# Convolutional gated mixing, linear recurrence and softmax-routed experts over image rows

A Trainium2 kernel in raw Bass, and a series of changes to it. Each change is traced through the code, then its result is given.

The kernel walks 28 pairs of image rows in a software pipeline: `body(it, q)` works on up to six steps at once, from `it` to `it - 5`, with buffers chosen by the parity `q`, and `drive` unrolls six steps, loops over the middle and unrolls the tail. Sync loads the rows into `xa`, `xb` and `xc` and stores `ostage`; the tensor engine forms the products in eight PSUM banks; the scalar engine applies Tanh, Relu, Square and Exp; the vector engine and Pool do the elementwise work, the hi/lo splits (the scalar engine writes some of the high parts) and the powers. A setup, most of it before the pipeline, loads and transforms the weights, zeroes padding on Pool through the `fills` list, and derives the recurrence constants from `logs`. Every ordering between engines is an explicit semaphore, with `after` turning a step number into a count and skipping steps that do not exist.

## The inputs

The reference program's inputs, by name, type and shape:

~~~text
x: float32 [8, 64, 56, 56]
L0_tok_W1: float32 [576, 64]
L0_tok_b1: float32 [64]
L0_tok_W2: float32 [64, 576]
L0_tok_b2: float32 [576]
L0_tok_W3: float32 [576, 64]
L0_tok_b3: float32 [64]
L0_attn_nu_log: float32 [128]
L0_attn_theta_log: float32 [128]
L0_attn_gamma_log: float32 [128]
L0_attn_B_re: float32 [128, 64]
L0_attn_B_im: float32 [128, 64]
L0_attn_C_re: float32 [64, 128]
L0_attn_C_im: float32 [64, 128]
L0_attn_D: float32 [64, 64]
L0_ffn_Wr: float32 [64, 8]
L0_ffn_br: float32 [8]
L0_ffn_W1: float32 [8, 64, 64]
L0_ffn_b1: float32 [8, 64]
L0_ffn_g1: float32 [8, 64]
L0_ffn_be1: float32 [8, 64]
L0_ffn_m1: float32 [8, 64]
L0_ffn_v1: float32 [8, 64]
L0_ffn_W2: float32 [8, 64, 64]
L0_ffn_b2: float32 [8, 64]
L0_ffn_g2: float32 [8, 64]
L0_ffn_be2: float32 [8, 64]
L0_ffn_m2: float32 [8, 64]
L0_ffn_v2: float32 [8, 64]
L0_ffn_Wo: float32 [8, 64, 64]
L0_ffn_bo: float32 [8, 64]
~~~

## The kernel

This version passes the check below. Parts that the changes do not touch are left out, as marked.

~~~python
from contextlib import ExitStack
import concourse.bass as bass
from concourse import mybir
F32 = mybir.dt.float32
F32R = mybir.dt.float32r
I32 = mybir.dt.int32
ALU = mybir.AluOpType
ACT = mybir.ActivationFunctionType
AX_X = mybir.AxisListType.X
NB, C, HH, WW = 8, 64, 56, 56
PAIRS = HH // 2
TOK = NB * WW
TAPS = 9
NS = 128
T = 4
J = WW // T
BJ = NB * J
CH = 2 * J
NE = 8
NQ = NE // 2
LN_EPS = 1e-5
BN_EPS = 1e-3
FULL = 6
LAST = 5
GBANKS = 4
TURN_BACK_AT = 1
FILLS = 20
S_TILES = [("s", k) for k in range(9)]
L_TILES = [("l1", 0), ("l1", 1)]
# ... lines 30 to 33 left out
G_TILES = S_TILES + L_TILES
NG = len(G_TILES)
LAG = {"s": 1, "l1": 4, "l2": 4}
PER = {"s": 9, "l1": 8, "l2": 8}
CONST_AT = {"ident": (128, 0, 128), "center": (128, 128, 128), "emask": (32, 256, 8), "ehalf": (32, 264, 128),
            "pmask": (32, 392, 2), "dup8": (8, 394, 32)}
CONST_COLUMNS = 426
def valid(step):
    return not isinstance(step, int) or 0 <= step < PAIRS
def g_bank(parity, idx):
    return (NG * parity + idx) % GBANKS
# ... lines 45 to 54 left out
def drive(eng, body, before=None):
    for it in range(FULL):
        if before and it in before:
            before[it]()
        body(it, it % 2)
    with eng.Fori(0, (PAIRS - FULL) // 2) as i:
        for k in range(2):
            body(2 * i + (FULL + k), (FULL + k) % 2)
    for it in range(PAIRS, PAIRS + LAST + 1):
        body(it, it % 2)
def after(eng, sem, step, per=1, n=None):
    if valid(step):
        eng.wait_ge(sem, per * step + (per if n is None else n))
def middle(ap, axis, n):
    v = ap.unsqueeze(axis)
    shape = list(v.shape)
    shape[axis] = n
    return v.broadcast_to(shape)
def build(nc, d, out):
    with ExitStack() as ctx:
        def sb(name, shape, dt=F32):
            return ctx.enter_context(nc.sbuf_tensor(name, shape, dt))
        def sem(name):
            return ctx.enter_context(nc.semaphore(name))
        bank = [ctx.enter_context(nc.psum_tensor(f"bank{i}", [128, 512], F32)) for i in range(8)]
        B_HO, B_FY, B_T, B_M = 4, 5, 6, 7
        consts = sb("consts", [128, CONST_COLUMNS])
        def constant(name):
            rows, at, columns = CONST_AT[name]
            return consts[0:rows, at:at + columns]
# ... lines 85 to 140 left out
        w_rt = sb("w_rt", [128, 16])
        br_row = sb("br_row", [1, 2, NE])
        ones_row = sb("ones_row", [1, 128])
        halfpow = sb("halfpow", [112, 8])
# ... lines 145 to 150 left out
        h1s = sb("h1s", [128, 2, 2, TOK], F32R)
        gate = sb("gate", [128, 4, TOK])
        gated = sb("gated", [128, 4, TOK])
        h = sb("h", [128, 2, TOK])
# ... lines 155 to 174 left out
        lrec = sb("lrec", [WW, 2])
        wfull = sb("wfull", [WW, 16])
        wtok = sb("wtok", [128, 32])
        wmask = sb("wmask", [32, 8, WW], F32R)
        wts = sb("wts", [32, WW])
        csts = sb("csts", [128, WW])
        h2c = sb("h2c", [128, TOK])
        wbs = sb("wbs", [128, 8, WW])
        z1 = sb("z1", [128, 4, TOK])
        z2 = sb("z2", [128, 4, TOK])
        fin = sb("fin", [128, TOK])
        ostage = sb("ostage", [BJ, 2, 2, T * C])
        (consts_in, tok_in, ssm_in, ffn_in, logs_in, pads_zeroed, gate_assembled, tok_high, tok_weights, exps_ready, angles_ready, trig_ready, g_ready,
         win_turned, ct_turned, ct_ready, lag_made, ssm_weights, bnvar_ready, bnpow_ready,
         pcol_made, adiag_ready, arow_made, c2m_ready, cst_made, ffn_weights, dve_chain, x_split, xlo_ready,
         h1hi_ready, h1s_ready, wfull_ready, whi_ready, csts_ready, h2c_ready) = [sem(n) for n in (
             "consts_in", "tok_in", "ssm_in", "ffn_in", "logs_in", "pads_zeroed", "gate_assembled", "tok_high", "tok_weights", "exps_ready", "angles_ready", "trig_ready",
             "g_ready", "win_turned", "ct_turned", "ct_ready", "lag_made", "ssm_weights",
             "bnvar_ready", "bnpow_ready", "pcol_made", "adiag_ready", "arow_made", "c2m_ready", "cst_made", "ffn_weights", "dve_chain",
             "x_split", "xlo_ready", "h1hi_ready", "h1s_ready", "wfull_ready", "whi_ready", "csts_ready", "h2c_ready")]
        x_in = [sem("x_in0"), sem("x_in1")]
        stored = [sem("stored0"), sem("stored1")]
        (conv_done, h1_ready, s_done, gate_ready, gated_ready, mix_part, h_ready,
         ft_done, sq_ready, ssum_ready, var_ready, rstd_ready, xnt_ready, bt_done, xn_ready,
         u_done, m_ready, uin_ready, carry_a, carry_b, carry_ready, z_ready, n_ready, st_ready, y_done, h2_ready,
         fsum_ready, rt_done, lmax_ready, lsub_ready, lexp_ready, lsum_ready, lrec_ready, wtok_ready, wt_done, wmask_ready,
         wts_ready, wb_done, wbs_ready, l1_done, z1_ready, l2_done, z2_ready, l3_part, fin_ready,
         ot_done, out_ready) = [sem(n) for n in (
             "conv_done", "h1_ready", "s_done", "gate_ready", "gated_ready", "mix_part", "h_ready",
# ... lines 204 to 215 left out
        xn_ready = [xn_ready, sem("xn_ready2")]
        xhi_ready = [sem("xhi_ready"), sem("xhi_ready2")]
        x_rows = d["x"].rearrange("b c (p q) w -> q p c b w", q=2)
        o_rows = out.rearrange("b (p q j t) c -> q p b j (t c)", q=2, j=J, t=T)
        w1v = d["L0_tok_W1"].rearrange("(c ki kj) n -> c ki kj n", ki=3, kj=3)
        w3v = d["L0_tok_W3"].rearrange("(c ki kj) n -> c ki kj n", ki=3, kj=3)
        halves = (slice(0, 64), slice(64, 128))
        other = (halves[1], halves[0])
        def gate_input(k, r):
            if k < 6:
                return xa[:, r, :, k // 2:k // 2 + WW]
            return xc[:, k - 6, r] if k < 8 else xb[:, r]
        loads = {"consts": 1, "tok": 20, "logs": 3, "ssm": 0, "ffn": 0}
        def twice(src, axis=0):
            return middle(src, axis, 2)
        block = ctx.enter_context(nc.Block())
        def x_arrived(eng, s, q):
            eng.wait_ge(x_in[q], 64 * s + (128 - 64 * q))
        @block.sync
        def _(sp):
            def load_x(s, q):
                if not valid(s):
                    return
                if not (isinstance(s, int) and s < 2):
                    after(sp, conv_done, s - 2)
                    after(sp, gated_ready, s - 2, 9)
                below = xz_view() if isinstance(s, int) and s == PAIRS - 1 else x_rows[0][s + 1]
                above = xz_view() if isinstance(s, int) and s == 0 else x_rows[1][s - 1]
                for half in range(2):
                    sp.dma_start(xa[halves[half], q, :, 1:WW + 1], x_rows[half][s]).then_inc(x_in[q], 16)
                    sp.dma_start(xb[halves[half], q, :, 0:WW - 1], (below, above)[half][:, :, 1:WW]).then_inc(x_in[q], 16)
                for par, row in ((0, above), (1, below)):
                    sp.dma_start(xc[0:64, par, q, :, 1:WW], row[:, :, 0:WW - 1]).then_inc(x_in[q], 16)
                    sp.dma_start(xc[64:128, par, q], row).then_inc(x_in[q], 16)
            def xz_view():
                return d["zeros"].rearrange("c (b w) -> c b w", b=NB)
            def ld(group, dst, src):
                loads[group] += 1
                sp.dma_start(dst, src).then_inc({"ssm": ssm_in, "ffn": ffn_in}[group], 16)
            for k, n in enumerate(("nu_log", "theta_log", "gamma_log")):
                sp.dma_start(logs[:, k:k + 1], d[f"L0_attn_{n}"].rearrange("(c k) -> c k", k=1)).then_inc(logs_in, 16)
            for k, n in enumerate(("re", "im")):
                ld("ssm", c_raw[:, k, :], d[f"L0_attn_C_{n}"])
                ld("ssm", b_raw[:, k], twice(d[f"L0_attn_B_{n}"], 1))
            ld("ssm", d_raw[:], twice(d["L0_attn_D"], 1))
            for s in range(2):
                load_x(s, s)
            for k, n in enumerate(("b1", "m1", "be1", "b2", "m2", "be2", "g1", "g2", "v1", "v2")):
                ld("ffn", praw[NQ * k:NQ * k + NQ, :], d[f"L0_ffn_{n}"].rearrange("(q e) h -> q (e h)", e=2))
            for hf in halves:
                ld("ffn", w_l1[hf, :].rearrange("p (e h) -> p e h", e=NE), d["L0_ffn_W1"].rearrange("e d h -> d e h"))
            ld("ffn", wr_raw[:], twice(d["L0_ffn_Wr"]))
            w2v = d["L0_ffn_W2"].rearrange("(q e) h k -> e h q k", e=2)
            for e in range(2):
                ld("ffn", w_l2[halves[e], :, halves[e]], w2v[e])
            ld("ffn", w_l3[:], d["L0_ffn_Wo"].rearrange("(q e) h k -> (e h) q k", e=2))
            ld("ffn", bo_raw[:], d["L0_ffn_bo"])
            ld("ffn", br_row[:], twice(d["L0_ffn_br"].rearrange("(o e) -> o e", o=1), 1))
            def store(s, q):
                if valid(s):
                    after(sp, out_ready, s)
                    for par in range(2):
                        sp.dma_start(o_rows[par][s], ostage[:, q, par, :]).then_inc(stored[q], 16)
            def body_io(it, q):
                s = it + 1
                if not isinstance(s, int) or s >= 2:
                    load_x(s, (q + 1) % 2)
                store(it - 5, (q + 1) % 2)
            for it in range(FULL):
                body_io(it, it % 2)
            with sp.Fori(0, (PAIRS - FULL) // 2 - 1) as i:
                for k in range(2):
                    body_io(2 * i + (FULL + k), (FULL + k) % 2)
            for it in range(PAIRS - 2, PAIRS + LAST + 1):
                body_io(it, it % 2)
            for q in range(2):
                sp.wait_ge(stored[q], 16 * PAIRS)
        @block.gpsimd
        def _(pool):
            fills = [(xa[:, :, :, 0:1], 0.0), (xa[:, :, :, WW + 1:WW + 2], 0.0), (xb[:, :, :, WW - 1:WW], 0.0),
                     (xc[0:64, :, :, :, 0:1], 0.0), (w_conv[0:64, 3, 0:64], 0.0), (w_conv[64:128, 3, 64:128], 0.0),
                     (w_mixB[0:64, 0:64], 0.0), (w_mixB[64:128, 64:128], 0.0), (w_gateB[0:64, 0:64], 0.0),
                     (w_gateB[64:128, 64:128], 0.0), (w_l2[0:64, :, 64:128], 0.0), (ones_row[:], 1.0), (onesq[:], 1.0),
                     (w_l2[64:128, :, 0:64], 0.0), (c2m[:], 0.0), (wtok[:], 0.0), (w_rt[:], 0.0),
                     (u[:], 0.0), (halfpow[:], -0.5), (bnhalf[:], -0.5)]
            assert len(fills) == FILLS
            for k, (tile, value) in enumerate(fills):
                nc.gpsimd.memset(tile, value).then_inc(pads_zeroed, 1)
                pool.wait_ge(pads_zeroed, k + 1)
            pool.wait_ge(tok_in, 16 * loads["tok"])
            nc.gpsimd.tensor_scalar(w_mixB[:], w_mixB[:], 0.5, None, ALU.mult).then_inc(tok_weights, 1)
            nc.gpsimd.tensor_scalar(w_mixA[:], w_mixA[:], 0.5, None, ALU.mult).then_inc(tok_weights, 1)
            pool.wait_ge(tok_high, 1)
            nc.gpsimd.tensor_tensor(w_conv_lo[:], w_conv[:, 0:3], w_conv_hi[:].bitcast(F32), ALU.subtract)\
                .then_inc(tok_weights, 1)
            nc.gpsimd.tensor_tensor(w_gate_lo[:], w_gate[:], w_gate_hi[:].bitcast(F32), ALU.subtract)\
                .then_inc(tok_weights, 1)
            def batch_norms():
                pool.wait_ge(bnvar_ready, 1)
                nc.gpsimd.tensor_tensor(acol[:].rearrange("p a q -> p (a q)"),
                                        acol[:].rearrange("p a q -> p (a q)"), bnhalf[:], ALU.pow).then_inc(bnpow_ready, 1)
            def body(it, q):
                c, b, y, dd = it, it - 2, it - 3, it - 4
                if valid(b):
                    after(pool, var_ready[0], b)
                    after(pool, xnt_ready[0], b - 1)
                    nc.gpsimd.tensor_tensor(rstd[:, 0, :], varr[:, 0, :], halfpow[:], ALU.pow).then_inc(rstd_ready[0], 1)
                if valid(c):
                    after(pool, x_split, c)
                    nc.gpsimd.tensor_tensor(xa_lo[:], xa[:, q], xa_hi[:].bitcast(F32), ALU.subtract).then_inc(xlo_ready, 1)
                if valid(y):
                    after(pool, var_ready[1], y)
                    after(pool, xnt_ready[1], y - 1)
                    nc.gpsimd.tensor_tensor(rstd[:, 1, :], varr[:, 1, :], halfpow[:], ALU.pow).then_inc(rstd_ready[1], 1)
                if valid(b):
                    after(pool, m_ready, b, 2)
                    after(pool, z_ready, b - 1)
                    nc.gpsimd.tensor_tensor(u[:, 0:NB, 1:], m_cos[:, 0:NB], m_sin[:, NB:], ALU.add).then_inc(uin_ready, 1)
                    nc.gpsimd.tensor_tensor(u[:, NB:, 1:], m_cos[:, NB:], m_sin[:, 0:NB], ALU.subtract).then_inc(uin_ready, 1)
                    after(pool, n_ready, b, 2)
                    after(pool, y_done, b - 1)
                    nc.gpsimd.tensor_tensor(xst[:, 0:NB], n_cos[:, 0:NB], n_sin[:, NB:], ALU.subtract).then_inc(st_ready, 1)
                    nc.gpsimd.tensor_tensor(xst[:, NB:], n_cos[:, NB:], n_sin[:, 0:NB], ALU.add).then_inc(st_ready, 1)
                if valid(dd):
                    after(pool, csts_ready, dd)
                    after(pool, h2_ready, dd)
                    after(pool, fin_ready, dd - 1)
                    nc.gpsimd.tensor_tensor(h2c[:].rearrange("p (b w) -> p b w", b=NB),
                                            h2[:, q, :].rearrange("p (b w) -> p b w", b=NB), middle(csts[:], 1, NB),
                                            ALU.add).then_inc(h2c_ready, 1)
            drive(pool, body, {3: batch_norms})
        @block.scalar
        def _(act):
            tok_loads = []
            def ld(dst, src):
                tok_loads.append(act.dma_start(dst, src).then_inc(tok_in, 16))
            act.dma_start(consts[:], d["consts"]).then_inc(consts_in, 16)
            ld(w2raw[:], twice(d["L0_tok_W2"]))
            ld(b2raw[:], twice(d["L0_tok_b2"].rearrange("(c k) -> c k", k=TAPS)))
            ld(b1col[:], twice(d["L0_tok_b1"].rearrange("(c k) -> c k", k=1)))
            ld(b3col[:], twice(d["L0_tok_b3"].rearrange("(c k) -> c k", k=1)))
            for half, col, ki in ((0, 0, 1), (0, 1, 0), (1, 0, 2), (1, 1, 1)):
                ld(w_conv[halves[half], 0:3, halves[col]], w1v[:, ki])
                ld(w_mixA[:, 0:6].rearrange("p (kj k) n -> p k kj n", k=2)[halves[half], col], w3v[:, ki])
            for par, ki in ((0, 0), (1, 2)):
                ld(w_convC[:, par], w1v[:, ki, 0:2].rearrange("c kj n -> kj c n"))
                ld(w_mixA[:, 6 + par], w3v[:, ki, 0:2].rearrange("c kj n -> kj c n"))
                ld(w_conv[other[par], 3, halves[par]], w1v[:, ki, 2])
                ld(w_mixB[other[par], halves[par]], w3v[:, ki, 2])
            assert len(tok_loads) == loads["tok"]
            act.wait_ge(angles_ready, 1)
            nc.scalar.activation(trig[:], ang[:, 3, :], ACT.Sin).then_inc(trig_ready, 1)
            act.wait_ge(pads_zeroed, FILLS)
            act.wait_ge(tok_in, 16 * loads["tok"])
            w2t = w2raw[:].rearrange("p (c ki kj) -> p ki kj c", ki=3, kj=3)
            b2t = b2raw[:].rearrange("p (ki kj) -> p ki kj", ki=3)
            wg = w_gate[:, 0:6].rearrange("p (kj k) n -> p k kj n", k=2)
            b2o = b2col[:, 0:6].rearrange("p (kj k) -> p k kj", k=2)
            for par, col, ki in ((0, 0, 1), (0, 1, 2), (1, 0, 0), (1, 1, 1)):
                nc.scalar.copy(wg[:, par, :, halves[col]], w2t[:, ki])
                nc.scalar.activation(b2o[halves[col], par], b2t[halves[col], ki], ACT.Copy, scale=0.5)
            for par, ki in ((0, 0), (1, 2)):
                for kj in range(2):
                    nc.scalar.copy(w_gate[:, 6 + par, halves[kj]], w2t[:, ki, kj])
                    nc.scalar.activation(b2col[halves[kj], 6 + par:7 + par], b2t[halves[kj], ki, kj:kj + 1], ACT.Copy,
                                         scale=0.5)
                nc.scalar.activation(b2col[other[par], 8:9], b2t[other[par], ki, 2:3], ACT.Copy, scale=0.5)
                nc.scalar.copy(w_gateB[halves[par], other[par]], w2t[halves[par], ki, 2]).then_inc(gate_assembled, 1)
            act.wait_ge(gate_assembled, 2)
            nc.scalar.copy(w_conv_hi[:], w_conv[:, 0:3])
            nc.scalar.copy(w_gate_hi[:], w_gate[:]).then_inc(tok_high, 1)
            def square(ln, s, q):
                if valid(s):
                    after(act, ft_done[ln], s)
                    after(act, ssum_ready[ln], s - 1)
                    nc.scalar.activation(sq[:, ln, :], bank[B_T][0:BJ, :], ACT.Square).then_inc(sq_ready[ln], 1)
            def turned_back(ln, s, q, dst):
                if valid(s):
                    after(act, bt_done[ln], s)
                    for par in range(2):
                        v = bank[B_M][halves[par], 0:TOK].rearrange("p (t g) -> p g t", t=T)
                        nc.scalar.copy(dst[halves[par], q, par, :].rearrange("p (g t) -> p g t", t=T), v)\
                            .then_inc(xhi_ready[ln], 1)
            def body(it, q):
                c, a, b, y, dd, f = it, it - 1, it - 2, it - 3, it - 4, it - 5
                r = (q + 1) % 2
                def tanh(k):
                    if valid(a):
                        after(act, s_done, a, 9, k + 1)
                        after(act, gated_ready, a if k >= 4 else a - 1, 9, k - 3 if k >= 4 else k + 6)
                        g = bank[g_bank(q, k)][:, 0:TOK]
                        nc.scalar.activation(gate[:, k % 4, :], g, ACT.Tanh, bias=b2col[:, k:k + 1], scale=0.5)\
                            .then_inc(gate_ready, 1)
                tanh(0)
                tanh(1)
                if valid(dd):
                    after(act, lsub_ready, dd)
                    after(act, lsum_ready, dd - 1)
                    nc.scalar.activation(lexp[:], lsub[:], ACT.Exp).then_inc(lexp_ready, 1)
                square(0, b, q)
                tanh(2)
                tanh(3)
                if valid(f):
                    after(act, ot_done, f)
                    if valid(f - 2):
                        act.wait_ge(stored[r], 32 * (((f - 2) if isinstance(f, int) else f - 2) // 2) + 32) \
                            if isinstance(f, int) else act.wait_ge(stored[r], 16 * (f - 2) + (32 if r == 0 else 16))
                    nc.scalar.copy(ostage[:, r].rearrange("p q (t c) -> p t q c", t=T),
                                   bank[B_FY][0:BJ, :].rearrange("p (t q c) -> p t q c", t=T, q=2)).then_inc(out_ready, 1)
                tanh(4)
                if valid(dd):
                    after(act, wb_done, dd)
                    after(act, z2_ready, dd - 1, 8)
                    nc.scalar.copy(wbs[:], bank[B_M][:, 0:TOK].rearrange("p (q x) -> p q x", q=8)).then_inc(wbs_ready, 1)
                    after(act, h2c_ready, dd - 1)
                    nc.scalar.copy(csts[:], bank[B_M][:, TOK:TOK + WW]).then_inc(csts_ready, 1)
                tanh(5)
                tanh(6)
# ... lines 434 to 439 left out
                if valid(c):
                    after(act, conv_done, c)
                    after(act, s_done, c - 2, 9)
                    for par in range(2):
                        nc.scalar.activation(h1s[halves[par], q, par, :], bank[B_FY][halves[par], 0:TOK], ACT.Relu,
                                             bias=b1col[halves[par], 0:1]).then_inc(h1hi_ready, 1)
                    nc.scalar.activation(h1[:, q, :], bank[B_FY][:, 0:TOK], ACT.Relu, bias=b1col[:, 0:1]).then_inc(h1_ready, 1)
                if valid(a):
                    after(act, mix_part, a, 9)
                    after(act, h2_ready, a - 2)
                    nc.scalar.activation(h[:, r, :], bank[B_HO][:, 0:TOK], ACT.Identity, bias=b3col[:, 0:1]).then_inc(h_ready, 1)
                for k in range(8):
                    if k == TURN_BACK_AT + 2 and valid(y):
                        after(act, l1_done, y - 2, 8)
                        turned_back(1, y, r, xn2)
                    if valid(dd):
                        after(act, l1_done, dd, 8, k + 1)
                        after(act, l2_done, dd if k >= 4 else dd - 1, 8, k - 3 if k >= 4 else k + 5)
                        g = bank[g_bank(q, G_TILES.index(("l1", k)))][:, 0:TOK]
                        nc.scalar.activation(z1[:, k % 4, :], g, ACT.Relu, bias=c1col[:, k // 2:k // 2 + 1])\
                            .then_inc(z1_ready, 1)
            drive(act, body, {4: lambda: act.wait_ge(ffn_weights, 1)})
        @block.vector
        def _(dve):
            chain = [0]
            def link(ins):
                chain[0] += 1
                ins.then_inc(dve_chain, 1)
                dve.wait_ge(dve_chain, chain[0])
            V = nc.vector
            def exp_of(dst, x, width):
                n, p, sc = small[:, 0:width], small[:, 8:8 + width], small_i[:, 0:width]
                red = small[:, 16:16 + width]
                link(V.tensor_scalar(n, x, 1.4426950408889634, MAGIC, ALU.mult, ALU.add))
                link(V.tensor_scalar(n, n, MAGIC, None, ALU.subtract))
                link(V.tensor_scalar(n, n, -126.0, 127.0, ALU.max, ALU.min))
                link(V.scalar_tensor_tensor(red, n, -0.693145751953125, x, ALU.mult, ALU.add))
                link(V.scalar_tensor_tensor(red, n, -1.4286068203094172e-06, red, ALU.mult, ALU.add))
                link(V.tensor_scalar(p, red, 1.0 / 5040.0, None, ALU.mult))
                for f in (720.0, 120.0, 24.0, 6.0, 2.0, 1.0):
                    link(V.scalar_tensor_tensor(p, p, 1.0 / f, red, ALU.add, ALU.mult))
                link(V.tensor_scalar(p, p, 1.0, None, ALU.add))
                link(V.tensor_scalar(sc, n, 127.0, 8388608.0, ALU.add, ALU.mult))
                link(V.tensor_tensor(dst, p, sc.bitcast(F32), ALU.mult))
            TWO_PI_HI, TWO_PI_LO, MAGIC = 6.28125, 0.0019353071795864769, 12582912.0
            dve.wait_ge(logs_in, 16 * loads["logs"])
            exp_of(exps[:], logs[:], 3)
            V.tensor_copy(ang[:, 0, 0:1], exps[:, 1:2])
            link(V.tensor_scalar(ang[:, 0, 1:2], exps[:, 1:2], 1.5707963267948966, None, ALU.add))
            link(V.tensor_scalar(ang[:, 1, :], ang[:, 0, :], 0.15915494309189535, MAGIC, ALU.mult, ALU.add))
            link(V.tensor_scalar(ang[:, 1, :], ang[:, 1, :], MAGIC, None, ALU.subtract))
            link(V.scalar_tensor_tensor(ang[:, 2, :], ang[:, 1, :], -TWO_PI_HI, ang[:, 0, :], ALU.mult, ALU.add))
            link(V.scalar_tensor_tensor(ang[:, 3, :], ang[:, 1, :], -TWO_PI_LO, ang[:, 2, :], ALU.mult, ALU.add))
            V.tensor_scalar(ang[:, 3, :], ang[:, 3, :], 3.1415925, -3.1415925, ALU.min, ALU.max).then_inc(angles_ready, 1)
            V.tensor_scalar(small[:, 24:25], exps[:, 0:1], -1.0, None, ALU.mult)
            link(V.tensor_scalar(small[:, 25:26], exps[:, 0:1], -float(T), None, ALU.mult))
            exp_of(mags[:], small[:, 24:26], 2)
            dve.wait_ge(ssm_in, 16 * loads["ssm"])
            dve.wait_ge(pads_zeroed, FILLS)
            dve.wait_ge(trig_ready, 1)
            def first_term(at, x, s, w):
                return V.tensor_scalar(powers[:, 0:x.shape[1], at:at + w], x, s[0], None, ALU.mult)
            def second_term(dst, at, x, s, w):
                V.scalar_tensor_tensor(dst[:, 0], x[:, 1], s[2], powers[:, 0, at:at + w], ALU.mult, ALU.add)
                ins = V.scalar_tensor_tensor(dst[:, 1], x[:, 0], s[1], powers[:, 1, at:at + w], ALU.mult, ALU.add)
                if dst.shape[1] == 3:
                    ins = V.scalar_tensor_tensor(dst[:, 2], x[:, 0], s[2], powers[:, 2, at:at + w], ALU.mult, ALU.add)
                return ins
            def column(numbers, k):
                return [numbers[:, c, k:k + 1] for c in range(3)]
            V.memset(lam[:, 0, 0:1], 1.0)
# ... lines 511 to 514 left out
            for first, m in ((lam[:, :, 1:2], mags[:, 0:1]), (stepper[:, :, 0:1], 1.0)):
                V.tensor_scalar(first[:, 0], trig[:, 1:2], m, None, ALU.mult)
                V.tensor_scalar(first[:, 1], trig[:, 0:1], m, None, ALU.mult)
                ins = V.tensor_scalar(first[:, 2], trig[:, 0:1], m, -1.0, ALU.mult, ALU.mult)
            link(ins)
            dv = decay[:].rearrange("p (g c) -> p g c", c=CH + 1)
            V.tensor_scalar(dv[:, :, 1:], dv[:, :, 1:], mags[:, 1:2], None, ALU.add)
            V.tensor_scalar(g_in[:, 0], b_raw[:].rearrange("p k a c -> p k (a c)"), exps[:, 2:3], None, ALU.mult)
            for m in range(1, 8):
                s, n = column(stepper, m - 1), 1 << max(m - 3, 0)
# ... lines 525 to 536 left out
                if m >= 3:
                    for c, other_c, si in ((0, 1, s[2]), (1, 0, s[1])):
                        dst = rot[:, c, 1 + n:1 + n + w]
                        ins = V.scalar_tensor_tensor(dst, rot[:, other_c, 1:1 + w], si, dst, ALU.mult, ALU.add)
                if m == 3:
                    V.tensor_copy(rot[:, 0, 0:1], stepper[:, 0, 2:3])
# ... lines 543 to 549 left out
            for k in range(1, T):
                for c, si in ((0, 2), (1, 1)):
                    ins = V.scalar_tensor_tensor(g_in[:, k, c], g_in[:, 0, 1 - c], lam[:, si, k:k + 1], g_in[:, k, c],
                                                 ALU.mult, ALU.add)
            ins.then_inc(g_ready, 1)
            dve.wait_ge(ct_turned, 1)
            V.tensor_copy(ct[:, 0, :], bank[2][:, 0:C])
# ... lines 557 to 576 left out
            def split(hi, lo, w):
                link(V.tensor_copy(hi, w))
                return V.tensor_tensor(lo, w, hi.bitcast(F32), ALU.subtract)
            def expert_weights():
                dve.wait_ge(ffn_in, 16 * loads["ffn"])
                dve.wait_ge(pcol_made, 1)
                link(V.tensor_copy(pcol[:].rearrange("p a q -> p (a q)"), bank[0][:, 0:40]))
                V.tensor_scalar(acol[:], pcol[:, 8:10], BN_EPS, None, ALU.add).then_inc(bnvar_ready, 1)
                dve.wait_ge(bnpow_ready, 1)
                link(V.tensor_tensor(acol[:], acol[:], pcol[:, 6:8], ALU.mult))
                dve.wait_ge(consts_in, 16 * loads["consts"])
                for k in range(2 * NQ):
                    V.tensor_scalar(adiag[:, k, :], ident, acol[:, k // NQ, k % NQ:k % NQ + 1], None, ALU.mult)
# ... lines 590 to 612 left out
            def channel_sums(ln, s):
                if valid(s):
                    after(dve, sq_ready[ln], s)
                    V.tensor_reduce(ssum[:, ln, :], sq[:, ln, :].rearrange("p (g c) -> p g c", c=C), AX_X, ALU.add)\
                        .then_inc(ssum_ready[ln], 1)
            def variance(ln, s):
                if valid(s):
                    after(dve, ssum_ready[ln], s)
                    after(dve, rstd_ready[ln], s - 1)
                    V.tensor_scalar(varr[:, ln, :], ssum[:, ln, :], 1.0 / C, LN_EPS, ALU.mult, ALU.add)\
                        .then_inc(var_ready[ln], 1)
            def normalise(ln, s):
                if valid(s):
                    after(dve, rstd_ready[ln], s)
                    after(dve, bt_done[ln], s - 1)
                    V.tensor_tensor(xnt[:, ln, :].rearrange("p (g c) -> p g c", c=C), hct, middle(rstd[:, ln, :], 2, C),
                                    ALU.mult).then_inc(xnt_ready[ln], 1)
            def body(it, q):
                c, a, b, y, dd, f = it, it - 1, it - 2, it - 3, it - 4, it - 5
                r = (q + 1) % 2
                def gating(k):
                    if valid(a):
                        after(dve, gate_ready, a, 9, k + 1)
                        after(dve, mix_part, a if k >= 4 else a - 1, 9, k - 3 if k >= 4 else k + 6)
                        V.scalar_tensor_tensor(gated[:, k % 4, :].rearrange("p (b w) -> p b w", b=NB),
                                               gate[:, k % 4, :].rearrange("p (b w) -> p b w", b=NB), 1.0, gate_input(k, r),
                                               ALU.add, ALU.mult).then_inc(gated_ready, 1)
                def low_parts(ln, s, buf, dst):
                    if valid(s):
                        for par in range(2):
                            after(dve, xhi_ready[ln], s, 2, par + 1)
                            v = bank[B_M][halves[par], 0:TOK].rearrange("p (t g) -> p g t", t=T)
                            hi, lo = (dst[hf, buf, par, :].rearrange("p (g t) -> p g t", t=T) for hf in (halves[par], other[par]))
                            V.tensor_tensor(lo, v, hi.bitcast(F32), ALU.subtract).then_inc(xn_ready[ln], 1)
                def softmax_max():
                    if valid(dd):
                        lg = bank[B_M][0:WW, 0:16].rearrange("p (r e) -> p r e", r=2)
                        after(dve, rt_done, dd)
                        V.tensor_reduce(lmax[:], lg, AX_X, ALU.max).then_inc(lmax_ready, 1)
                        after(dve, lmax_ready, dd)
                        V.tensor_tensor(lsub[:].rearrange("p (r e) -> p r e", r=2), lg, middle(lmax[:], 2, NE), ALU.subtract)\
                            .then_inc(lsub_ready, 1)
                def softmax_sum():
                    if valid(dd):
                        after(dve, lexp_ready, dd)
                        V.tensor_reduce(lsum[:], lexp[:].rearrange("p (r e) -> p r e", r=2), AX_X, ALU.add)\
                            .then_inc(lsum_ready, 1)
                def softmax_reciprocal():
                    if valid(dd):
                        after(dve, lsum_ready, dd)
                        V.reciprocal(lrec[:], lsum[:]).then_inc(lrec_ready, 1)
                def softmax_weights():
                    if valid(dd):
                        after(dve, lrec_ready, dd)
                        after(dve, wt_done, dd - 1)
                        V.tensor_tensor(wfull[:].rearrange("p (r e) -> p r e", r=2), lexp[:].rearrange("p (r e) -> p r e", r=2),
                                        middle(lrec[:], 2, NE), ALU.mult).then_inc(wfull_ready, 1)
                def weights_high():
                    if valid(dd):
                        after(dve, wfull_ready, dd)
                        V.tensor_copy(wtok[0:WW, 0:16].bitcast(F32R), wfull[:]).then_inc(whi_ready, 1)
                def weights_low():
                    if valid(dd):
                        after(dve, whi_ready, dd)
                        V.tensor_tensor(wtok[0:WW, 16:32], wfull[:], wtok[0:WW, 0:16], ALU.subtract).then_inc(wtok_ready, 1)
                def split_rows():
                    if valid(c):
                        x_arrived(dve, c, q)
                        after(dve, conv_done, c - 1)
                        V.tensor_copy(xa_hi[:], xa[:, q]).then_inc(x_split, 1)
                def spread_weights():
                    if valid(dd):
                        after(dve, wt_done, dd)
                        after(dve, wb_done, dd - 1)
                        V.tensor_tensor(wmask[:], middle(bank[B_M][0:32, 64:64 + WW], 1, 8), middle(emask, 2, WW),
                                        ALU.mult).then_inc(wmask_ready, 1)
                        V.tensor_copy(wts[:], bank[B_M][0:32, 64:64 + WW]).then_inc(wts_ready, 1)
                def second_residual():
                    if valid(y):
                        after(dve, y_done, y)
                        after(dve, h2c_ready, y - 2)
                        after(dve, ft_done[1], y - 2)
                        V.tensor_tensor(h2[:, r, :], bank[B_FY][:, 0:TOK], h[:, r, :], ALU.add).then_inc(h2_ready, 1)
# ... lines 696 to 720 left out
                if valid(c):
                    after(dve, h1_ready, c)
                    for par in range(2):
                        after(dve, h1hi_ready, c, 2, par + 1)
                        V.tensor_tensor(h1s[other[par], q, par, :], h1[halves[par], q, :],
                                        h1s[halves[par], q, par, :].bitcast(F32), ALU.subtract).then_inc(h1s_ready, 1)
                def expert(k):
                    if valid(dd):
# ... lines 729 to 736 left out
                if valid(b):
# ... lines 738 to 740 left out
                    for dst, tr in ((m_cos, 0), (m_sin, 1)):
                        V.tensor_tensor(dst[:], src, middle(rot[:, tr, 1:1 + CH], 1, 2 * NB), ALU.mult).then_inc(m_ready, 1)
                    if not (isinstance(b, int) and b == 0):
                        zl = z[:, :, CH:CH + 1].rearrange("p (k b) o -> p k (b o)", k=2)
# ... lines 745 to 780 left out
        def _(pe):
            def mm(dst, lhsT, rhs, start=True, stop=True):
                return nc.tensor.matmul(dst, lhsT, rhs, start=start, stop=stop, skip_group_check=True)
            pe.wait_ge(consts_in, 16 * loads["consts"])
            pe.wait_ge(ssm_in, 16 * loads["ssm"])
            for c in range(2):
                ins = nc.tensor.transpose(bank[2][:, C * c:C * c + C], c_raw[:, c, :], ident[0:C, 0:C])
            ins.then_inc(ct_turned, 1)
            pe.wait_ge(g_ready, 1)
            for k in range(T):
                for c in range(2):
# ... lines 792 to 802 left out
            ins.then_inc(lag_made, 1)
            pe.wait_ge(tok_weights, 4)
            pe.wait_ge(ssm_weights, 1)
            def expert_weights():
                after(pe, gate_ready, 1, 9)
                pe.wait_ge(ffn_in, 16 * loads["ffn"])
                nc.tensor.transpose(bank[0][:, 0:40], praw[:], ident[0:40, 0:40]).then_inc(pcol_made, 1)
                pe.wait_ge(adiag_ready, 1)
# ... lines 811 to 816 left out
            def free_bank(it, q, idx):
                prev = g_previous(it, q, idx)
                if prev:
                    kind, k, s = prev
                    after(pe, {"s": gate_ready, "l1": z1_ready, "l2": z2_ready}[kind], s, PER[kind], k + 1)
                return bank[g_bank(q, idx)][:, 0:TOK]
            def body(it, q):
# ... lines 824 to 837 left out
                def mix_product(k):
# ... lines 839 to 845 left out
                    ins.then_inc(mix_part, 1)
                def turn(ln, s, src):
                    if not valid(s):
                        return
                    for t in range(T):
                        ins = mm(bank[B_T][0:BJ, 128 * t:128 * t + 128], src(t), center)
                    ins.then_inc(ft_done[ln], 1)
                def turn_back(ln, s):
                    if not valid(s):
                        return
                    after(pe, xnt_ready[ln], s)
                    for t in range(T):
                        ins = nc.tensor.transpose(bank[B_M][:, BJ * t:BJ * t + BJ], xnt[:, ln, 128 * t:128 * t + 128],
                                                  ident[0:BJ, 0:BJ])
                    ins.then_inc(bt_done[ln], 1)
                def logits():
                    if valid(dd):
                        after(pe, fsum_ready, dd)
                        mm(bank[B_M][0:WW, 0:16], fsum[:], w_rt[:], True, False)
                        mm(bank[B_M][0:WW, 0:16], ones_row[:, 0:WW], br_row[:].rearrange("p r e -> p (r e)"), False, True)\
                            .then_inc(rt_done, 1)
                def output_turn():
                    if valid(f):
                        after(pe, fin_ready, f)
                        after(pe, h1_ready, it - 1)
                        for t in range(T):
                            ins = nc.tensor.transpose(bank[B_FY][0:BJ, 128 * t:128 * t + 128], fin[:, t::T], ident)
                        ins.then_inc(ot_done, 1)
# ... lines 874 to 894 left out
                def weights_turn():
                    if valid(dd):
                        after(pe, wtok_ready, dd)
                        nc.tensor.transpose(bank[B_M][0:32, 64:192], wtok[:], ident).then_inc(wt_done, 1)
                def weights_spread():
                    if valid(dd):
                        after(pe, wmask_ready, dd)
                        after(pe, wts_ready, dd)
                        mm(bank[B_M][:, 0:TOK], ehalf_r[:], wmask[:].rearrange("p q x -> p (q x)"))
                        mm(bank[B_M][:, TOK:TOK + WW], w_cst[:], wts[:]).then_inc(wb_done, 1)
# ... lines 905 to 915 left out
                def conv_outer():
                    if valid(c):
                        for par in range(2):
                            mm(bank[B_FY][halves[par], 0:TOK], w_convC[:, par, :], xc[:, par, q], False, False)
                        mm(bank[B_FY][:, 0:TOK], w_conv[:, 3, :], xb[:, q], False, True).then_inc(conv_done, 1)
                logits()
                gate_product(0)
# ... lines 923 to 956 left out
                def l1(k):
                    if valid(dd):
                        o = free_bank(it, q, G_TILES.index(("l1", k)))
                        ws = slice(128 * (k // 2), 128 * (k // 2) + 128)
                        if k == 0:
                            after(pe, xn_ready[1], dd, 2)
                        mm(o, w_l1_hi[:, ws], xn2[:, q, k % 2, :], True, False)
                        mm(o, w_l1_lo[:, ws], xn2[:, q, k % 2, :], False, True).then_inc(l1_done, 1)
                def l2(k):
                    if valid(dd):
                        o = free_bank(it, q, G_TILES.index(("l2", k)))
                        after(pe, z1_ready, dd, 8, k + 1)
                        mm(o, w_l2[:, k // 2, :], z1[:, k % 4, :]).then_inc(l2_done, 1)
                def l3(k):
                    if valid(dd):
                        if k == 0:
                            after(pe, h_ready, a)
                        after(pe, z2_ready, dd, 8, k + 1)
                        mm(bank[B_HO][halves[k % 2], 0:TOK], w_l3[:, k // 2, :], z2[:, k % 4, :], k < 2, k >= 6)\
                            .then_inc(l3_part, 1)
# ... lines 977 to 1001 left out
_INS = ["x", "L0_tok_W1", "L0_tok_b1", "L0_tok_W2", "L0_tok_b2", "L0_tok_W3", "L0_tok_b3",
# ... lines 1003 to 1020 left out
def kernel(**inputs):
# ... lines 1022 to 1029 left out
    for name, a in given.items():
        arrays[f"in_{name}_dram"] = a
        d[name] = nc.dram_tensor(f"in_{name}_dram", a.shape, _mybir.dt.from_np(a.dtype), kind="ExternalInput").ap()
    out = nc.dram_tensor("out_0_dram", (NB, HH * WW, C), F32, kind="ExternalOutput").ap()
# ... lines 1034 to 1037 left out
~~~

## The check

Each version is built for the chip and then run in the instruction-level simulator with its race detector on. The run must end, and the outputs must be finite and agree with the reference within bounds. A version can fail by a data race (a PSUM bank conflict among them), a semaphore race, a deadlock, NaN or inf, wrong values, a read of memory that it has not written, or a refusal by the build. The simulator fills memory that was never written with NaN and refuses most reads of bytes that still belong to an earlier tile.

## Change 1, to the kernel above

~~~diff
--- before.py
+++ after.py
@@ -264,13 +264,15 @@
                 ld("ffn", praw[NQ * k:NQ * k + NQ, :], d[f"L0_ffn_{n}"].rearrange("(q e) h -> q (e h)", e=2))
             for hf in halves:
                 ld("ffn", w_l1[hf, :].rearrange("p (e h) -> p e h", e=NE), d["L0_ffn_W1"].rearrange("e d h -> d e h"))
-            ld("ffn", wr_raw[:], twice(d["L0_ffn_Wr"]))
+                ld("ffn", wr_raw[hf, :], d["L0_ffn_Wr"])
             w2v = d["L0_ffn_W2"].rearrange("(q e) h k -> e h q k", e=2)
+            wov = d["L0_ffn_Wo"].rearrange("(q e) h k -> e h q k", e=2)
             for e in range(2):
                 ld("ffn", w_l2[halves[e], :, halves[e]], w2v[e])
-            ld("ffn", w_l3[:], d["L0_ffn_Wo"].rearrange("(q e) h k -> (e h) q k", e=2))
+                ld("ffn", w_l3[halves[e]], wov[e])
             ld("ffn", bo_raw[:], d["L0_ffn_bo"])
-            ld("ffn", br_row[:], twice(d["L0_ffn_br"].rearrange("(o e) -> o e", o=1), 1))
+            for k in range(2):
+                ld("ffn", br_row[:, k, :], d["L0_ffn_br"].rearrange("(o e) -> o e", o=1))
             def store(s, q):
                 if valid(s):
                     after(sp, out_ready, s)
~~~

The change replaces the single loads of `wr_raw`, `w_l3` and `br_row` with two loads each, one per partition half or per row copy, all through `ld("ffn", ...)`. Two things are to be checked: whether each new destination slice receives the same source elements as in the single load, and whether every wait on `ffn_in` uses a count that includes all the loads now issued.

`twice(d["L0_ffn_Wr"])` repeated Wr along a new leading axis, so partition 64k + c received row c; `wr_raw[hf, :]` gives each half the same rows. In the single `w_l3` load, `(e h) q k` puts row h of expert 2q + e at partition 64e + h. `wov[e]` is `h q k` for that e and lands in `halves[e]`, so every element keeps its place. `br_row` is `[1, 2, NE]`, and the loads fill `k` = 0 and 1, the copies that `twice` on axis 1 made. The new destinations are disjoint.

Each `ld` call adds 1 to `loads["ffn"]` and 16 to `ffn_in`. There are now 10 calls for `praw`, 2 each for `w_l1`, `wr_raw`, `w_l2`, `w_l3` and `br_row`, and 1 for `bo_raw`: 21, where there were 18. Both printed waits, on the vector and tensor engines, use `16 * loads["ffn"]` below the sync stream, which is 336. The Trainium skill's page "DMA: Bandwidth & Descriptors" takes only a full count as data landed, and 336 needs all 21 loads.

Verdict: it passes the check.

Result: the version passed the check.

## Change 2, to the kernel above

~~~diff
--- before.py
+++ after.py
@@ -384,6 +384,8 @@
             act.wait_ge(gate_assembled, 2)
             nc.scalar.copy(w_conv_hi[:], w_conv[:, 0:3])
             nc.scalar.copy(w_gate_hi[:], w_gate[:]).then_inc(tok_high, 1)
+            act.wait_ge(angles_ready, 1)
+            nc.scalar.activation(trig[:], ang[:, 3, :], ACT.Sin).then_inc(trig_ready, 1)
             def square(ln, s, q):
                 if valid(s):
                     after(act, ft_done[ln], s)
~~~

The change adds, after the `w_gate_hi` copy on the scalar engine, a wait on `angles_ready` and a Sin activation from `ang[:, 3, :]` into `trig` that increments `trig_ready`. Two things are to be checked: whether the vector engine's reads of `trig` after its `trig_ready` wait are ordered against every write of `trig`, and whether `ang[:, 3, :]` holds the reduced angles whenever the scalar engine reads it.

`trig` now has two writers, both `nc.scalar.activation(trig[:], ang[:, 3, :], ACT.Sin)`, each adding 1 to `trig_ready`. The vector engine passes `dve.wait_ge(trig_ready, 1)` on the first increment, then reads `trig` in `V.tensor_scalar(first[:, 0], trig[:, 1:2], m, None, ALU.mult)` and the two lines below it, once for `lam` and once for `stepper`. Before the second write the scalar engine waits on `pads_zeroed`, `tok_in` and `gate_assembled`, raised by Pool, DMAs and itself, and again on `angles_ready`. That one reached 1 at the vector clamp of `ang[:, 3, :]`, ahead of all six reads, so the repeated wait covers none of them. The Trainium skill's page "Trainium Architecture — The Big Picture" has engines synchronise only through semaphores, so the second write is unordered against the reads.

The clamp itself carries `.then_inc(angles_ready, 1)`, and both activations wait for it, so both read reduced angles. They store equal values, and a chip's numbers would not change; the ordering is missing all the same, and `trig` has a data race.

Verdict: it fails with a data race.

Result: the version failed with a data race.

~~~text
RaceCondition: Single-core race (core 0)
WRITE(trig) without proper synchronization with prior op READ(trig) which is DVE instruction #48, but this WRITE is only synchronized with DVE instructions through #22.
Prior Instruction I-1456 : DVE TensorScalarPtr out=[dt.float32@stepper_set:[[21, 128], [1, 1]]] in=[dt.float32@trig_set+1:[[2, 128], [1, 1]], 1] op0=AluOpType.mult reverse0=False op1=AluOpType.bypass reverse1=False apply_transpose=False is_tensor_scalar_addr=False is_scalar_tensor_tensor=False is_tensor_tensor_scan=False negate_second_output=False 
Current Instruction I-584 : ACT Activation wait:S[angles_ready]>=1 out=[dt.float32@trig_set:[[2, 128], [1, 2]]] in=[dt.float32@ang_set+6:[[8, 128], [1, 2]], 0, 1, 0] func=ActivationFunctionType.Sin  update:S[trig_ready]++1
~~~

## Change 3, to the kernel above

~~~diff
--- before.py
+++ after.py
@@ -495,7 +495,6 @@
             link(V.tensor_scalar(small[:, 25:26], exps[:, 0:1], -float(T), None, ALU.mult))
             exp_of(mags[:], small[:, 24:26], 2)
             dve.wait_ge(ssm_in, 16 * loads["ssm"])
-            dve.wait_ge(pads_zeroed, FILLS)
             dve.wait_ge(trig_ready, 1)
             def first_term(at, x, s, w):
                 return V.tensor_scalar(powers[:, 0:x.shape[1], at:at + w], x, s[0], None, ALU.mult)
~~~

The change removes the vector engine's `pads_zeroed` wait, leaving the `ssm_in` and `trig_ready` waits around it. Two things are to be checked: whether the vector setup that follows touches no buffer in `fills` before its memset is known to be complete, and whether the vector engine's later accesses to `c2m`, `w_rt`, `wtok` and `u` are ordered after Pool's memsets by other semaphore waits.

The printed setup lines below the removed wait work on `lam`, `stepper`, `powers`, `decay`, `g_in`, `rot` and `ct`, none of them in `fills`. For the later buffers, `weights_high` writes `wtok` downstream of `lexp_ready`, which the scalar engine raises past its own `act.wait_ge(pads_zeroed, FILLS)`, and Pool raises `bnpow_ready` and `uin_ready` after its 20th memset wait. Waits on these carry every memset with them.

What decides is `xa`. `V.tensor_copy(xa_hi[:], xa[:, q])` in `split_rows` reads all 58 columns, while `load_x` writes `1:WW + 1`; columns 0 and 57 come only from the first two `fills`. At step 0, `x_arrived` waits for `x_in[0]` at 128, which is 8 DMAs of 16 from sync, a stream that never waits on `pads_zeroed`. `after(dve, conv_done, c - 1)` has step -1 and emits nothing. Of the setup waits, `trig_ready` comes from a Sin issued before the scalar engine's pads wait, and `ct_turned` from transposes ahead of `pe.wait_ge(tok_weights, 4)`. `lexp_ready` belongs to step 4 of the pipeline, `uin_ready` to Pool's step 2 and `bnpow_ready` to its step 3, both of which follow `x_split`. The read of the pad columns races with Pool's memset.

Verdict: it fails with a data race.

Result: the version failed with a data race.

~~~text
RaceCondition: Single-core race (core 0)
READ(xa) without proper synchronization with prior op WRITE(xa) which is Pool instruction #5, but this READ is only synchronized with Pool instructions through #4.
Prior Instruction I-299 :  PL Memset out=[dt.float32@xa_set:[[928, 128], [58, 16]]] mode=Const constant=0  update:S[pads_zeroed]++1
Current Instruction I-1564 : DVE TensorCopy wait:S[x_in0]>=128 out=[dt.float32r@xa_hi_set:[[464, 128], [1, 464]]] in=[dt.float32@xa_set:[[928, 128], [1, 464]]]  update:S[x_split]++1
~~~
